# A change to a kernel

A Trainium2 kernel in Tile for eight cores. Each change is traced through the code before it is run; then its result is given, and at the end why.

## The inputs

From the reference program:

~~~python
kernel_name = 'mk_macaron_d1_jaxref_r8_f65872'
~~~

The reference program's inputs, by name, type and shape, before any split over the cores:

~~~text
L0_attn_x: bfloat16 [16, 256, 128]
L0_attn_context: bfloat16 [2, 256, 96]
L0_attn_Wq: bfloat16 [128, 1024]
L0_attn_Wk: bfloat16 [96, 1024]
L0_attn_Wv: bfloat16 [96, 1024]
L0_attn_Wout: bfloat16 [1024, 128]
L0_attn_bout: bfloat16 [128]
L0_ffn_gate_w: bfloat16 [8, 128]
L0_ffn_gate_b: bfloat16 [8]
L0_ffn_expert_bias: bfloat16 [8]
L0_ffn_w1: bfloat16 [8, 128, 512]
L0_ffn_b1: bfloat16 [8, 512]
L0_ffn_w2: bfloat16 [8, 512, 128]
L0_ffn_b2: bfloat16 [8, 128]
~~~

## The kernel

This version passes the check below.

~~~python
from contextlib import ExitStack
from concourse import mybir
import concourse.masks as masks
F32 = mybir.dt.float32
BF16 = mybir.dt.bfloat16
ALU = mybir.AluOpType
ACT = mybir.ActivationFunctionType
AX = mybir.AxisListType
P = 128
D = 128
NCH = 4
NE = 8
NFF = 4
H = 8
NK = 4
C = 96
LOGIT_SCALE = 1.5 * (128 ** -0.5)
GROUPS = [(0, 1), (2, 3)]
VST = 130
LAST = {(1, 2), (3, 2), (5, 2), (7, 2)}
GV = 512 + NK * VST
CORES = ("core_a", "core_b", "hbm")
def input_shard_spec():
    return {
        "L0_attn_x": (CORES, None, None),
        "L0_attn_Wq": (None, CORES),
        "L0_attn_Wk": (None, CORES),
        "L0_attn_Wv": (None, CORES),
        "L0_attn_Wout": (CORES, None),
    }
def kernel(tc, ins, outs):
    nc = tc.nc
    g = lambda k: ins[k][tuple(slice(None) for _ in ins[k].shape)]
    out = outs[0]
    with ExitStack() as st:
        cp = st.enter_context(tc.sbuf_pool(name="const", bufs=1))
        wk = st.enter_context(tc.sbuf_pool(name="work", bufs=2))
        ps = st.enter_context(tc.psum_pool(name="ps", bufs=1))
        def big(shape, dt=F32):
            return ps.tile(shape, dt, name="big", tag="big", bufs=4)
        def yt(shape, dt=F32):
            return ps.tile(shape, dt, name="yt", tag="yt", bufs=2)
        def sm(shape, dt=F32):
            return ps.tile(shape, dt, name="sm", tag="sm", bufs=2)
        x_sb = cp.tile([P, NCH, D], BF16, name="x_sb")
        nc.sync.dma_start(out=x_sb[:], in_=g("L0_attn_x").flatten_outer_dims().rearrange("(p c) d -> p c d", c=NCH))
        w1s = cp.tile([P, NE, 512], BF16, name="w1s")
        w1r = cp.tile([P, NE, 512], BF16, name="w1r")
        w1 = cp.tile([P, NE, 512], BF16, name="w1")
        w2 = cp.tile([P, NE, NFF, D], BF16, name="w2")
        def load_w1(e, n):
            nc.sync.dma_start(out=w1s[1:P, e:e + n, :], in_=g("L0_ffn_w1")[e:e + n, 1:P].rearrange("e d f -> d e f"))
            nc.sync.dma_start(out=w1r[1:P, e:e + n, :], in_=g("L0_ffn_w1")[e:e + n, 0:1].rearrange("e d f -> d e f").broadcast_to([P - 1, n, 512]))
        def load_w2(e, n):
            nc.sync.dma_start(out=w2[:, e:e + n], in_=g("L0_ffn_w2")[e:e + n].rearrange("e (p j) d -> p e j d", j=NFF))
        gw = cp.tile([NE, D], BF16, name="gw")
        nc.scalar.dma_start(out=gw[:], in_=g("L0_ffn_gate_w"))
        nc.scalar.dma_start(out=w1s[0:1, :, :], in_=g("L0_ffn_b1")[None, :, :])
        load_w1(0, 1)
        ctx_n = cp.tile([P, NK, C], BF16, name="ctx_n")
        nc.sync.dma_start(out=ctx_n[:], in_=g("L0_attn_context").flatten_outer_dims().rearrange("(p k) c -> p k c", k=NK))
        wkk = cp.tile([C, D], BF16, name="wkk")
        nc.sync.dma_start(out=wkk[:], in_=g("L0_attn_Wk"))
        load_w2(0, 1)
        wq = cp.tile([P, D], BF16, name="wq")
        nc.sync.dma_start(out=wq[:], in_=g("L0_attn_Wq"))
        load_w1(1, 1)
        load_w2(1, 1)
        wv = cp.tile([C, D], BF16, name="wv")
        nc.sync.dma_start(out=wv[:], in_=g("L0_attn_Wv"))
        wo = cp.tile([P, D], BF16, name="wo")
        nc.sync.dma_start(out=wo[:], in_=g("L0_attn_Wout"))
        for e in (2, 4, 6):
            load_w1(e, 2)
            load_w2(e, 2)
        zer = cp.tile([P, P], BF16, name="zer")
        nc.vector.memset(zer[:], 0.0)
        pre = cp.tile([P, 4], BF16, name="pre")
        nc.scalar.activation(pre[:], zer[:, 0:4], ACT.Exp)
        mhalf = cp.tile([P, NCH], F32, name="mhalf")
        nc.vector.memset(mhalf[:], -0.5)
        ones = cp.tile([P, P], BF16, name="ones")
        nc.vector.memset(ones[:], 1.0)
        nc.vector.memset(w1r[0:1, 0:2, :], 0.0)
        gv = cp.tile([P, GV], BF16, name="gv")
        idb = cp.tile([P, P], BF16, name="idb")
        masks.make_identity(nc, idb[:])
        rank = cp.tile([P, NCH, NE], F32, name="rank")
        nc.gpsimd.iota(rank[:], pattern=[[0, NCH], [-1, NE]], base=NE, channel_multiplier=0, allow_small_or_imprecise_dtypes=True)
        nc.gpsimd.memset(gv[:, 512:].rearrange("p (k v) -> p k v", v=VST)[:, :, 128:130], 1.0)
        gb = cp.tile([P, 2, NE], BF16, name="gb")
        nc.gpsimd.dma_start(out=gb[:, 0, :], in_=g("L0_ffn_gate_b")[None, :].broadcast_to([P, NE]))
        nc.gpsimd.dma_start(out=gb[:, 1, :], in_=g("L0_ffn_expert_bias")[None, :].broadcast_to([P, NE]))
        bo = cp.tile([P, D], BF16, name="bo")
        b2 = cp.tile([NE, D], BF16, name="b2")
        wup = big([P, P])
        for _ in range(24):
            nc.tensor.matmul(wup[:], zer[:], zer[:], start=True, stop=True)
        gb32 = cp.tile([P, NE], F32, name="gb32")
        gwT = cp.tile([P, NE], BF16, name="gwT")
        sgw = cp.tile([P, NE], F32, name="sgw")
        every = cp.tile([P, 8, GV], BF16, name="every")
        def fold_w1(e):
            eng = nc.vector if e in (0, 1, 3) else nc.gpsimd
            eng.tensor_tensor(w1[:, e, :], w1s[:, e, :], w1r[:, e, :], ALU.subtract)
        class Phase:
            pass
        def norm_steps(S, one=False):
            n, cs, x = S.n, S.cs, S.x
            stats = wk.tile([P, n, 6], F32, name="stats")
            mv = wk.tile([P, n, 2], F32, name="mv")
            for i, c in enumerate(cs):
                nc.vector.bn_stats(stats[:, i, :], x[:, c, :])
            for i, c in enumerate(cs):
                nc.vector.bn_aggr(mv[:, i, :], stats[:, i, :])
            ve = wk.tile([P, n], F32, name="ve")
            nc.vector.tensor_scalar(ve[:], mv[:, :, 1], 1e-5, None, ALU.add)
            rs = wk.tile([P, n], F32, name="rs")
            nc.gpsimd.tensor_tensor(rs[:], ve[:], mhalf[:, 0:n], ALU.pow)
            S.mv, S.rs = mv, rs
            yield
            hi = wk.tile([P, n, D], BF16, name="hi")
            f = 1 if one else 0
            if one:
                nc.vector.memset(hi[:, :, 0:1], 1.0)
            for i, c in enumerate(cs):
                nc.vector.tensor_scalar(hi[:, i, f:], x[:, c, f:], mv[:, i, 0:1], rs[:, i:i + 1], ALU.subtract, ALU.mult)
            S.hi = hi
            yield
            S.hiT = wk.tile([P, n * P], BF16, name="hiT")
            t_p = sm([P, n * P], BF16)
            for i in range(n):
                nc.tensor.transpose(t_p[:, i * P:(i + 1) * P], hi[:, i, :], idb[:])
            nc.vector.tensor_copy(S.hiT[:], t_p[:])
            yield
        def pick(S, lg):
            n = S.n
            mx = wk.tile([P, n], F32, name="mx")
            nc.vector.tensor_reduce(mx[:], lg[:], op=ALU.max, axis=AX.X)
            wr = wk.tile([P, n, NE], F32, name="wr")
            for i in range(n):
                nc.vector.scalar_tensor_tensor(wr[:, i, :], lg[:, i, :], mx[:, i:i + 1], rank[:, i, :], ALU.is_ge, ALU.mult)
            wm = wk.tile([P, n], F32, name="wm")
            nc.vector.tensor_reduce(wm[:], wr[:], op=ALU.max, axis=AX.X)
            S.ohh = wk.tile([P, n, NE], F32, name="ohh")
            for i in range(n):
                nc.vector.tensor_scalar(S.ohh[:, i, :], wr[:, i, :], wm[:, i:i + 1], 0.5, ALU.is_equal, ALU.mult)
            S.ohb = wk.tile([P, n, NE], BF16, name="ohb")
            nc.gpsimd.tensor_copy(S.ohb[:], S.ohh[:])
        def gate_raw(S):
            n, cs, x = S.n, S.cs, S.x
            t_p = sm([P, n * P], BF16)
            for i, c in enumerate(cs):
                nc.tensor.transpose(t_p[:, i * P:(i + 1) * P], x[:, c, :], idb[:])
            xT = wk.tile([P, n * P], BF16, name="loT")
            nc.scalar.copy(xT[:], t_p[:])
            yield
            lg_p = sm([P, n, NE])
            for i in range(n):
                nc.tensor.matmul(lg_p[:, i, :], xT[:, i * P:(i + 1) * P], gwT[:], start=True, stop=True)
            nm = wk.tile([P, n], F32, name="nm")
            nc.vector.tensor_scalar(nm[:], S.mv[:, :, 0], -1.0, None, ALU.mult)
            lg = wk.tile([P, n, NE], F32, name="lg")
            for i in range(n):
                nc.vector.scalar_tensor_tensor(lg[:, i, :], sgw[:], nm[:, i:i + 1], lg_p[:, i, :], ALU.mult, ALU.add)
            for i in range(n):
                nc.vector.scalar_tensor_tensor(lg[:, i, :], lg[:, i, :], S.rs[:, i:i + 1], gb32[:], ALU.mult, ALU.add)
            yield
            pick(S, lg)
            yield
        def gate_split(S):
            n, cs, x = S.n, S.cs, S.x
            xn = wk.tile([P, n, D], F32, name="xn")
            for i, c in enumerate(cs):
                nc.gpsimd.tensor_scalar(xn[:, i, :], x[:, c, :], S.mv[:, i, 0:1], S.rs[:, i:i + 1], ALU.subtract, ALU.mult)
            lo = wk.tile([P, n, D], BF16, name="lo")
            nc.gpsimd.tensor_tensor(lo[:], xn[:], S.hi[:], ALU.subtract)
            yield
            yield
            t_p = sm([P, n * P], BF16)
            for i in range(n):
                nc.tensor.transpose(t_p[:, i * P:(i + 1) * P], lo[:, i, :], idb[:])
            loT = wk.tile([P, n * P], BF16, name="loT")
            nc.vector.tensor_copy(loT[:], t_p[:])
            yield
            lg_p = sm([P, n, NE])
            for i in range(n):
                sl = slice(i * P, (i + 1) * P)
                nc.tensor.matmul(lg_p[:, i, :], S.hiT[:, sl], gwT[:], start=True, stop=False)
                nc.tensor.matmul(lg_p[:, i, :], loT[:, sl], gwT[:], start=False, stop=True)
            nc.vector.memset(S.hiT[0:1, :], 1.0)
            lg = wk.tile([P, n, NE], F32, name="lg")
            nc.vector.tensor_tensor(lg[:], lg_p[:], gb32[:, None, :].broadcast_to([P, n, NE]), ALU.add)
            yield
            pick(S, lg)
            yield
        def ffn_phase(x, cs, acc, raw=False, final=None, dve=()):
            S = Phase()
            S.x, S.cs, S.n, S.acc = x, cs, len(cs), acc
            n, N = S.n, S.n * P
            def pro():
                yield from norm_steps(S, one=raw)
                yield from (gate_raw(S) if raw else gate_split(S))
            def bias():
                ot_p = sm([NE, N], BF16)
                for i in range(n):
                    nc.tensor.transpose(ot_p[:, i * P:(i + 1) * P], S.ohb[:, i, :], idb[:])
                ohT = wk.tile([NE, N], BF16, name="ohT")
                nc.scalar.copy(ohT[:], ot_p[:])
                b_p = sm([P, n, D])
                for i in range(n):
                    nc.tensor.matmul(b_p[:, i, :], ohT[:, i * P:(i + 1) * P], b2[:], start=True, stop=True)
                a = acc[:, cs[0]:cs[-1] + 1, :]
                nc.vector.tensor_tensor(a, a, b_p[:], ALU.add)
            def head(e):
                hs = wk.tile([P, NFF, N], BF16, name="hs", bufs=3)
                for jj in range(0, NFF, 2):
                    h_p = big([P, 2, N])
                    for j in (jj, jj + 1):
                        nc.tensor.matmul(h_p[:, j - jj, :], w1[:, e, :].rearrange("d (p j) -> d j p", j=NFF)[:, j, :], S.hiT[:], start=True, stop=True)
                    if (e, jj) in dve:
                        nc.vector.tensor_scalar(hs[:, jj:jj + 2, :], h_p[:], 0.0, None, ALU.max)
                    else:
                        nc.scalar.activation(hs[:, jj:jj + 2, :], h_p[:], ACT.Relu)
                return hs
            def tail(e, hs):
                y_p = yt([P, n, D])
                for i in range(n):
                    for j in range(NFF):
                        nc.tensor.matmul(y_p[:, i, :], hs[:, j, i * P:(i + 1) * P], w2[:, e, j, :], start=(j == 0), stop=(j == NFF - 1))
                for i, c in enumerate(cs):
                    src = x if e == 0 else acc
                    dst = final[:, i * D:(i + 1) * D] if (final is not None and e == NE - 1) else acc[:, c, :]
                    nc.vector.scalar_tensor_tensor(dst, y_p[:, i, :], S.ohh[:, i, e:e + 1], src[:, c, :], ALU.mult, ALU.add)
                if e == 4:
                    bias()
            return pro(), head, tail
        def attn_phase(x, cs, acc):
            S = Phase()
            S.x, S.cs, S.n, S.acc = x, cs, len(cs), acc
            n, N = S.n, S.n * P
            def pro():
                a = slice(cs[0], cs[-1] + 1)
                yield from norm_steps(S)
                nc.gpsimd.tensor_tensor(acc[:, a, :], x[:, a, :], bo[:, None, :].broadcast_to([P, n, D]), ALU.add)
            def head(h):
                ex = wk.tile([P, NK, N], BF16, name="ex", bufs=3)
                for kk in range(0, NK, 2):
                    s_p = big([P, 2, N])
                    for k in (kk, kk + 1):
                        nc.tensor.matmul(s_p[:, k - kk, :], every[:, h, k * P:(k + 1) * P], S.hiT[:], start=True, stop=True)
                    nc.scalar.activation(ex[:, kk:kk + 2, :], s_p[:], ACT.Exp, scale=LOGIT_SCALE)
                return ex
            def tail(h, ex):
                o_p = yt([P, n, 256])
                for i in range(n):
                    for k in range(NK):
                        nc.tensor.matmul(o_p[:, i, 0:129], ex[:, k, i * P:(i + 1) * P], every[:, h, 512 + k * VST:512 + k * VST + 129], start=(k == 0), stop=(k == NK - 1))
                rc = wk.tile([P, n, 1], F32, name="rc")
                nc.vector.reciprocal(rc[:], o_p[:, :, 128:129])
                for i, c in enumerate(cs):
                    nc.vector.scalar_tensor_tensor(acc[:, c, :], o_p[:, i, 0:128], rc[:, i, :], acc[:, c, :], ALU.mult, ALU.add)
            return pro(), head, tail
        def prep():
            t_p = sm([C, NK, P], BF16)
            for k in range(NK):
                nc.tensor.transpose(t_p[:, k, :], ctx_n[:, k, :], idb[:])
            ctxT = cp.tile([C, NK * P], BF16, name="ctxT")
            nc.scalar.copy(ctxT[:], t_p[:].rearrange("c k p -> c (k p)"))
            q_p = sm([P, P], BF16)
            nc.tensor.transpose(q_p[:], wq[:], idb[:])
            wqT = cp.tile([P, P], BF16, name="wqT")
            nc.scalar.copy(wqT[:], q_p[:])
            k_p = big([P, 512])
            nc.tensor.matmul(k_p[:], wkk[:], ctxT[:], start=True, stop=True)
            kT = cp.tile([P, 512], BF16, name="kT")
            nc.scalar.copy(kT[:], k_p[:])
            yield
            nc.vector.tensor_tensor(gb32[:], gb[:, 0, :], gb[:, 1, :], ALU.add)
            g_p = sm([P, NE], BF16)
            nc.tensor.transpose(g_p[:], gw[:], idb[:NE, :NE])
            nc.vector.tensor_copy(gwT[:], g_p[:])
            yield
            s_p = sm([P, NE])
            nc.tensor.matmul(s_p[:], ones[:], gwT[:], start=True, stop=True)
            nc.vector.tensor_copy(sgw[:], s_p[:])
            gg_p = big([P, 512])
            nc.tensor.matmul(gg_p[:], wqT[:], kT[:], start=True, stop=True)
            nc.scalar.copy(gv[:, 0:512], gg_p[:])
            yield
            v_p = big([P, 512])
            nc.tensor.matmul(v_p[:], wv[:], ctxT[:], start=True, stop=True)
            vT = cp.tile([P, 512], BF16, name="vT")
            nc.scalar.copy(vT[:], v_p[:])
            yield
            vo_p = big([P, NK, D])
            for k in range(NK):
                nc.tensor.matmul(vo_p[:, k, :], vT[:, k * P:(k + 1) * P], wo[:], start=True, stop=True)
            nc.vector.tensor_copy(gv[:, 512:].rearrange("p (k v) -> p k v", v=VST)[:, :, 0:128], vo_p[:])
            yield
            nc.gpsimd.dma_start(out=b2[:], in_=g("L0_ffn_b2"))
            nc.gpsimd.dma_start(out=bo[:], in_=g("L0_attn_bout")[None, :].broadcast_to([P, D]))
            with tc.collective(replica_groups=[list(range(8))], shared_outs=[every[:]], sems=1) as cc:
                (recv,) = cc.sems
                cc.remote_dma_broadcast_einops(every[:], gv[:], remote_sem=recv, repeat="R p f -> S p R f")
                cc.wait_inc(recv, 16, acquire=[every[:]])
            yield
        NG = len(GROUPS)
        x1 = [cp.tile([P, NCH, D], F32, name=f"x1_{i}") for i in range(NG)]
        x2 = [cp.tile([P, NCH, D], F32, name=f"x2_{i}") for i in range(NG)]
        x3 = [cp.tile([P, NCH, D], F32, name=f"x3_{i}") for i in range(NG)]
        mine = [cp.tile([P, len(cs) * D], BF16, name=f"mine_{i}") for i, cs in enumerate(GROUPS)]
        full = [cp.tile([P, 8, len(cs) * D], BF16, name=f"full_{i}") for i, cs in enumerate(GROUPS)]
        phases = [ffn_phase(x_sb, cs, x1[i], raw=True) for i, cs in enumerate(GROUPS)]
        phases += [attn_phase(x1[i], cs, x2[i]) for i, cs in enumerate(GROUPS)]
        phases += [ffn_phase(x2[i], cs, x3[i], final=mine[i], dve=LAST if i else ()) for i, cs in enumerate(GROUPS)]
        def advance(gen, k=1):
            for _ in range(k):
                if next(gen, StopIteration) is StopIteration:
                    return
        def exhaust(gen):
            for _ in gen:
                pass
        def chain(*gs):
            for x in gs:
                yield from x
        pr = prep()
        p0 = phases[0][0]
        advance(p0, 1)
        fold_w1(0)
        advance(pr, 1)
        advance(p0, 1)
        advance(pr, 1)
        advance(p0, 1)
        fold_w1(1)
        for e in range(2, NE):
            nc.gpsimd.memset(w1r[0:1, e, :], 0.0)
            fold_w1(e)
        advance(pr, 1)
        advance(p0, 4)
        fill = chain(pr, phases[1][0])
        prev = None
        for pi, (_, head, tail) in enumerate(phases):
            for e in range(8):
                r = head(e)
                if prev is not None:
                    prev[0](*prev[1:])
                prev = (tail, e, r)
                advance(fill, 2 if pi == 0 else 1)
            exhaust(fill)
            fill = phases[pi + 2][0] if pi + 2 < len(phases) else iter(())
        prev[0](*prev[1:])
        ov = out[:, :, :].flatten_outer_dims().rearrange("(r p c) d -> p r c d", r=8, p=P)
        with tc.collective(replica_groups=[list(range(8))], shared_outs=[f[:] for f in full], sems=NG) as cc:
            for i in range(NG):
                cc.remote_dma_broadcast_einops(full[i][:], mine[i][:], remote_sem=cc.sems[i], repeat="R p f -> S p R f")
            for i in range(NG):
                cc.wait_inc(cc.sems[i], 16, acquire=[full[i][:]])
        for i, cs in enumerate(GROUPS):
            nc.sync.dma_start(out=ov[:, :, cs[0]:cs[-1] + 1, :], in_=full[i][:].rearrange("p r (c d) -> p r c d", d=D))
~~~

## The check

Each version is built for the chip and then run in the instruction-level simulator with its race detector on. The run must end, and the outputs must be finite and agree with the reference within bounds. A version can fail by a data race, a semaphore race, a deadlock, NaN or inf, wrong values, a read of memory that it has not written, or a refusal by the build. The simulator fills memory that was never written with NaN and refuses most reads of bytes that still belong to an earlier tile. Tile gives a tile its slot at its first write; tiles of one tag take their slots in the order in which the code first writes them, while other ready work may be reordered; a deadlock over slots is found when the kernel is built.

## Change 1, to the kernel above

~~~diff
--- before.py
+++ after.py
@@ -43,7 +43,8 @@
         def sm(shape, dt=F32):
             return ps.tile(shape, dt, name="sm", tag="sm", bufs=2)
         x_sb = cp.tile([P, NCH, D], BF16, name="x_sb")
-        nc.sync.dma_start(out=x_sb[:], in_=g("L0_attn_x").flatten_outer_dims().rearrange("(p c) d -> p c d", c=NCH))
+        xv = g("L0_attn_x").flatten_outer_dims().rearrange("(p c) d -> p c d", c=NCH)
+        nc.sync.dma_start(out=x_sb[:, 0:2, :], in_=xv[:, 0:2, :])
         w1s = cp.tile([P, NE, 512], BF16, name="w1s")
         w1r = cp.tile([P, NE, 512], BF16, name="w1r")
         w1 = cp.tile([P, NE, 512], BF16, name="w1")
@@ -53,6 +54,8 @@
             nc.sync.dma_start(out=w1r[1:P, e:e + n, :], in_=g("L0_ffn_w1")[e:e + n, 0:1].rearrange("e d f -> d e f").broadcast_to([P - 1, n, 512]))
         def load_w2(e, n):
             nc.sync.dma_start(out=w2[:, e:e + n], in_=g("L0_ffn_w2")[e:e + n].rearrange("e (p j) d -> p e j d", j=NFF))
+        zer = cp.tile([P, P], BF16, name="zer")
+        nc.vector.memset(zer[:], 0.0)
         gw = cp.tile([NE, D], BF16, name="gw")
         nc.scalar.dma_start(out=gw[:], in_=g("L0_ffn_gate_w"))
         nc.scalar.dma_start(out=w1s[0:1, :, :], in_=g("L0_ffn_b1")[None, :, :])
@@ -61,27 +64,34 @@
         nc.sync.dma_start(out=ctx_n[:], in_=g("L0_attn_context").flatten_outer_dims().rearrange("(p k) c -> p k c", k=NK))
         wkk = cp.tile([C, D], BF16, name="wkk")
         nc.sync.dma_start(out=wkk[:], in_=g("L0_attn_Wk"))
+        nc.sync.dma_start(out=w1r[0:1, 1:NE, :].rearrange("p e f -> p (e f)"), in_=zer[0:28, :])
+        load_w1(1, 1)
         load_w2(0, 1)
         wq = cp.tile([P, D], BF16, name="wq")
         nc.sync.dma_start(out=wq[:], in_=g("L0_attn_Wq"))
-        load_w1(1, 1)
+        nc.sync.dma_start(out=x_sb[:, 2:4, :], in_=xv[:, 2:4, :])
+        load_w1(2, 2)
         load_w2(1, 1)
+        load_w2(2, 2)
         wv = cp.tile([C, D], BF16, name="wv")
         nc.sync.dma_start(out=wv[:], in_=g("L0_attn_Wv"))
         wo = cp.tile([P, D], BF16, name="wo")
         nc.sync.dma_start(out=wo[:], in_=g("L0_attn_Wout"))
-        for e in (2, 4, 6):
-            load_w1(e, 2)
-            load_w2(e, 2)
-        zer = cp.tile([P, P], BF16, name="zer")
-        nc.vector.memset(zer[:], 0.0)
+        load_w1(4, 2)
+        load_w2(4, 2)
+        b2 = cp.tile([NE, D], BF16, name="b2")
+        nc.sync.dma_start(out=b2[:], in_=g("L0_ffn_b2"))
+        bo = cp.tile([P, D], BF16, name="bo")
+        nc.sync.dma_start(out=bo[:], in_=g("L0_attn_bout")[None, :].broadcast_to([P, D]))
+        load_w1(6, 2)
+        load_w2(6, 2)
         pre = cp.tile([P, 4], BF16, name="pre")
         nc.scalar.activation(pre[:], zer[:, 0:4], ACT.Exp)
         mhalf = cp.tile([P, NCH], F32, name="mhalf")
         nc.vector.memset(mhalf[:], -0.5)
         ones = cp.tile([P, P], BF16, name="ones")
         nc.vector.memset(ones[:], 1.0)
-        nc.vector.memset(w1r[0:1, 0:2, :], 0.0)
+        nc.vector.memset(w1r[0:1, 0:1, :], 0.0)
         gv = cp.tile([P, GV], BF16, name="gv")
         idb = cp.tile([P, P], BF16, name="idb")
         masks.make_identity(nc, idb[:])
@@ -91,20 +101,16 @@
         gb = cp.tile([P, 2, NE], BF16, name="gb")
         nc.gpsimd.dma_start(out=gb[:, 0, :], in_=g("L0_ffn_gate_b")[None, :].broadcast_to([P, NE]))
         nc.gpsimd.dma_start(out=gb[:, 1, :], in_=g("L0_ffn_expert_bias")[None, :].broadcast_to([P, NE]))
-        bo = cp.tile([P, D], BF16, name="bo")
-        b2 = cp.tile([NE, D], BF16, name="b2")
-        wup = big([P, P])
-        for _ in range(24):
-            nc.tensor.matmul(wup[:], zer[:], zer[:], start=True, stop=True)
         gb32 = cp.tile([P, NE], F32, name="gb32")
         gwT = cp.tile([P, NE], BF16, name="gwT")
         sgw = cp.tile([P, NE], F32, name="sgw")
         every = cp.tile([P, 8, GV], BF16, name="every")
         def fold_w1(e):
-            eng = nc.vector if e in (0, 1, 3) else nc.gpsimd
+            eng = nc.vector if e in (0, 2) else nc.gpsimd
             eng.tensor_tensor(w1[:, e, :], w1s[:, e, :], w1r[:, e, :], ALU.subtract)
         class Phase:
             pass
+        S0 = []
         def norm_steps(S, one=False):
             n, cs, x = S.n, S.cs, S.x
             stats = wk.tile([P, n, 6], F32, name="stats")
@@ -198,9 +204,11 @@
             S = Phase()
             S.x, S.cs, S.n, S.acc = x, cs, len(cs), acc
             n, N = S.n, S.n * P
+            S0.append(S)
             def pro():
                 yield from norm_steps(S, one=raw)
-                yield from (gate_raw(S) if raw else gate_split(S))
+                if not raw or cs[0]:
+                    yield from (gate_raw(S) if raw else gate_split(S))
             def bias():
                 ot_p = sm([NE, N], BF16)
                 for i in range(n):
@@ -261,45 +269,36 @@
                 for i, c in enumerate(cs):
                     nc.vector.scalar_tensor_tensor(acc[:, c, :], o_p[:, i, 0:128], rc[:, i, :], acc[:, c, :], ALU.mult, ALU.add)
             return pro(), head, tail
-        def prep():
+        ctxT = cp.tile([C, NK * P], BF16, name="ctxT")
+        wqT = cp.tile([P, P], BF16, name="wqT")
+        kT = cp.tile([P, 512], BF16, name="kT")
+        vT = cp.tile([P, 512], BF16, name="vT")
+        def prep_T():
             t_p = sm([C, NK, P], BF16)
             for k in range(NK):
                 nc.tensor.transpose(t_p[:, k, :], ctx_n[:, k, :], idb[:])
-            ctxT = cp.tile([C, NK * P], BF16, name="ctxT")
             nc.scalar.copy(ctxT[:], t_p[:].rearrange("c k p -> c (k p)"))
+        def prep():
             q_p = sm([P, P], BF16)
             nc.tensor.transpose(q_p[:], wq[:], idb[:])
-            wqT = cp.tile([P, P], BF16, name="wqT")
             nc.scalar.copy(wqT[:], q_p[:])
             k_p = big([P, 512])
             nc.tensor.matmul(k_p[:], wkk[:], ctxT[:], start=True, stop=True)
-            kT = cp.tile([P, 512], BF16, name="kT")
             nc.scalar.copy(kT[:], k_p[:])
             yield
-            nc.vector.tensor_tensor(gb32[:], gb[:, 0, :], gb[:, 1, :], ALU.add)
-            g_p = sm([P, NE], BF16)
-            nc.tensor.transpose(g_p[:], gw[:], idb[:NE, :NE])
-            nc.vector.tensor_copy(gwT[:], g_p[:])
-            yield
-            s_p = sm([P, NE])
-            nc.tensor.matmul(s_p[:], ones[:], gwT[:], start=True, stop=True)
-            nc.vector.tensor_copy(sgw[:], s_p[:])
             gg_p = big([P, 512])
             nc.tensor.matmul(gg_p[:], wqT[:], kT[:], start=True, stop=True)
             nc.scalar.copy(gv[:, 0:512], gg_p[:])
             yield
             v_p = big([P, 512])
             nc.tensor.matmul(v_p[:], wv[:], ctxT[:], start=True, stop=True)
-            vT = cp.tile([P, 512], BF16, name="vT")
             nc.scalar.copy(vT[:], v_p[:])
             yield
             vo_p = big([P, NK, D])
             for k in range(NK):
                 nc.tensor.matmul(vo_p[:, k, :], vT[:, k * P:(k + 1) * P], wo[:], start=True, stop=True)
-            nc.vector.tensor_copy(gv[:, 512:].rearrange("p (k v) -> p k v", v=VST)[:, :, 0:128], vo_p[:])
-            yield
-            nc.gpsimd.dma_start(out=b2[:], in_=g("L0_ffn_b2"))
-            nc.gpsimd.dma_start(out=bo[:], in_=g("L0_attn_bout")[None, :].broadcast_to([P, D]))
+            nc.scalar.copy(gv[:, 512:].rearrange("p (k v) -> p k v", v=VST)[:, :, 0:128], vo_p[:])
+            yield
             with tc.collective(replica_groups=[list(range(8))], shared_outs=[every[:]], sems=1) as cc:
                 (recv,) = cc.sems
                 cc.remote_dma_broadcast_einops(every[:], gv[:], remote_sem=recv, repeat="R p f -> S p R f")
@@ -324,31 +323,67 @@
         def chain(*gs):
             for x in gs:
                 yield from x
+        E = mybir.EngineType
+        wup = big([P, P])
+        def warm(k):
+            for _ in range(k):
+                nc.tensor.matmul(wup[:], zer[:], zer[:], start=True, stop=True)
         pr = prep()
         p0 = phases[0][0]
-        advance(p0, 1)
-        fold_w1(0)
-        advance(pr, 1)
-        advance(p0, 1)
-        advance(pr, 1)
-        advance(p0, 1)
-        fold_w1(1)
-        for e in range(2, NE):
-            nc.gpsimd.memset(w1r[0:1, e, :], 0.0)
-            fold_w1(e)
-        advance(pr, 1)
-        advance(p0, 4)
-        fill = chain(pr, phases[1][0])
+        p1 = phases[1][0]
+        with tc.manual_schedule(engines={E.PE, E.DVE, E.Activation, E.Pool}):
+            warm(18)
+            advance(p0)
+            g_p = sm([P, NE], BF16)
+            nc.tensor.transpose(g_p[:], gw[:], idb[:NE, :NE])
+            nc.vector.tensor_copy(gwT[:], g_p[:])
+            raw = gate_raw(S0[0])
+            next(raw)
+            warm(4)
+            s_p = sm([P, NE])
+            nc.tensor.matmul(s_p[:], ones[:], gwT[:], start=True, stop=True)
+            nc.vector.tensor_copy(sgw[:], s_p[:])
+            nc.vector.tensor_tensor(gb32[:], gb[:, 0, :], gb[:, 1, :], ALU.add)
+            fold_w1(0)
+            warm(4)
+            prep_T()
+            warm(6)
+            advance(p0)
+            advance(p0)
+            next(raw)
+            fold_w1(1)
+        order = [(0, 0), (0, 1), (0, 2), (0, 3)]
+        for e in range(4, 8):
+            order += [(1, e - 4), (0, e)]
+        order += [(1, e) for e in range(4, 8)]
+        for p in range(2, 6):
+            order += [(p, e) for e in range(8)]
+        fills = {}
+        def at(u, gen, k=1):
+            fills.setdefault(u, []).append((gen, k))
+        at(0, raw)
+        for u in range(4):
+            at(u, p1, 2)
+        for u in range(4, 9):
+            at(u, pr)
+        at(1, pr)
+        for u in range(12, 16):
+            at(u, phases[2][0], 1 if u < 15 else 9)
+        for p in range(3, 6):
+            for k in range(8):
+                at(8 * (p - 1) + k, phases[p][0], 1 if k < 7 else 9)
+        folds = {0: 2, 1: 3, 3: 4, 5: 5, 7: 6, 9: 7}
         prev = None
-        for pi, (_, head, tail) in enumerate(phases):
-            for e in range(8):
-                r = head(e)
-                if prev is not None:
-                    prev[0](*prev[1:])
-                prev = (tail, e, r)
-                advance(fill, 2 if pi == 0 else 1)
-            exhaust(fill)
-            fill = phases[pi + 2][0] if pi + 2 < len(phases) else iter(())
+        for u, (p, e) in enumerate(order):
+            _, head, tail = phases[p]
+            r = head(e)
+            if prev is not None:
+                prev[0](*prev[1:])
+            prev = (tail, e, r)
+            for gen, k in fills.get(u, ()):
+                advance(gen, k)
+            if u in folds:
+                fold_w1(folds[u])
         prev[0](*prev[1:])
         ov = out[:, :, :].flatten_outer_dims().rearrange("(r p c) d -> p r c d", r=8, p=P)
         with tc.collective(replica_groups=[list(range(8))], shared_outs=[f[:] for f in full], sems=NG) as cc:
~~~

### Trace

1. The diff, in order.
 - `x_sb` is loaded in two halves from `xv`: chunks 0:2, then 2:4.
 - `zer` and its memset move up.
 - A sync DMA writes `w1r[0:1, 1:NE, :]` from `zer[0:28, :]`. The DVE memset shrinks to expert 0, and the Pool memsets of row 0 go.
 - Weight loads are reordered; `b2` and `bo` move from the Pool queue to sync.
 - The `wup` warm-up moves down (tag `big`).
 - `fold_w1` uses DVE for experts 0 and 2, Pool for the others.
 - `S0` collects Phase objects; the first raw phase no longer runs `gate_raw` inside `pro`.
 - `prep` loses the ctx transpose (now `prep_T`), the `gwT`/`sgw`/`gb32` work and two DMAs. Its `vo_p` copy moves to ScalarE.
 - A `tc.manual_schedule` block orders PE, DVE, Activation and Pool.
 - `order`, `fills` and `folds` replace the nested phase loop.

2. Zero DMA: does it cover row 0? The destination is 7 × 512 = 3584 bf16 elements in partition 0, viewed as [1, 3584]. The source is 28 × 128 = 3584 elements. The counts agree, and the source takes its partitions from dim 0. `zer` is memset before this line and never rewritten. The two shapes differ, [1, 3584] against [28, 128]; the printed lines do not show whether the builder wants equal shapes or equal counts. The Trainium skill's DMA page describes access patterns split into descriptors and states no equal-shape rule. This stays a residual build risk. The dtypes match, so HWDGE does no cast here.

3. Is all of `w1r` written before the folds? Row 0 of expert 0 comes from the DVE memset, and row 0 of experts 1 to 7 from this DMA. Rows 1 to 127 come from `load_w1` for 0, 1, then pairs 2, 4, 6. Row 0 of `w1s` comes from the scalar DMA. Each fold traces these writes as dependencies, so the removed Pool memsets leave no unwritten byte.

4. `b2` and `bo` on sync: would a cast be needed? HWDGE cannot cast. The kept loads of x, w1, w2, b1, gate_w and the attention weights already go through sync or scalar into BF16 tiles. These sources must therefore be BF16; b2 and bout are not among them, but b1 is a bias of the same layer. A differing dtype for these two is unlikely. Their readers, `bias()` and the attention `pro`, come after the loads.

5. The manual block, engine by engine. `sm` first writes, with two slots: `g_p`, raw `t_p`, `s_p`, ctx `t_p`, hiT `t_p`, `lg_p`.
 - `s_p` needs `g_p` released: the `gwT` copy on DVE comes earlier.
 - ctx `t_p` needs raw `t_p` released: `nc.scalar.copy(xT...)` comes earlier.
 - hiT `t_p` needs `s_p` released: the `sgw` copy is earlier on DVE.
 - `lg_p` needs ctx `t_p` released: the `ctxT` copy is earlier on ACT.

 DVE order is statistics, gwT, sgw, gb32, fold 0, hi, hiT copy, nm, lg. `rs` from Pool needs only `ve` and `mhalf`; fold 1 on Pool is last. Is there a cycle? PE waits for hi, hi waits for fold 0 by queue order, and fold 0 waits only for DMAs and an earlier memset. The zero DMA on sync waits for the `zer` memset, ahead of all of this. No cycle is formed.

6. `wup` takes one `big` slot at `warm(18)` and last writes at `warm(6)`. Nothing else in the block uses `big`, and later heads have all four after its release. Banks stay at 4 + 2 + 2 = 8.

7. Does the first phase still get its gate? `S0[0]` is group 0's Phase, since the list comprehension builds it first. `advance(p0)` runs three times: mv/rs, hi, hiT. `next(raw)` first builds xT, which reads only x; its second call reads `S.mv`, `S.rs`, `sgw`, `gb32` and `gwT`, all written above. `at(0, raw)` runs `pick` after head (0,0). The first tail is emitted at u=1 and reads `S.ohh`: set.

8. Group 1: `at(u, p1, 2)` for u=0..3 gives eight advances against six yields. u=0 makes rs and hi, u=1 hiT and xT, u=2 lg and pick. Head (1,0) is at u=4, its tail at u=5. Both are in time.

9. `prep` steps: u=1 q/k, u=4 gg, u=5 v, u=6 vo, u=7 collective, u=8 end. `ctxT` is written in the manual block. The gv columns 128:130 come from the Pool memset and the rest from gg and vo, so the broadcast source is full. `every` is first read at u=16. The ScalarE copy from PSUM to BF16 in SBUF is a legal operand pair.

10. Folds against heads. Fold 2 is emitted at u=0, head (0,2) at u=2; fold 3 at u=1, head at u=3; fold 4 at u=3, head (0,4) at u=5; fold 5 at u=5, head u=7; fold 6 at u=7, head u=9; fold 7 at u=9, head u=11. Group 1 uses each expert after group 0 does. Every read of `w1[:, e]` follows its write.

11. Interleaving and the `hiT` tag with two slots: could a third tile block? p0's hiT is last read by head (0,7) at u=11 and p1's by head (1,7) at u=15. Phase 2 writes its hiT at u=14, taking p0's slot. Phase 3 reaches hiT at u=18, in p1's slot. Phase 4 starts at u=24, after phase 2's last head at u=23. `ohh` of phases 0 and 1 fills two slots and the next is phase 4's. `hs` has two live tiles of three. No slot is awaited by its own holder.

12. Data across phases: phase 2's statistics at u=12 follow tail (0,7), emitted in the same unit before the fills. Phase 3's at u=16 follow tail (1,7). Phase 4's at u=24 follow tail (2,7). The group-0 bias runs in tail (0,4) at u=6, with `ohb` made at u=0. Attention at u=15 finishes `pro` with nine advances, so `acc` is seeded before tail (2,0). Phase 4 needs eight yields and gets seven plus nine.

13. Names: `g` is not rebound, only `g_p`; the outer `raw` does not shadow `ffn_phase`'s parameter. The moved tiles `ctxT`, `wqT`, `kT` and `vT` keep their sizes, so space hardly changes.

14. Weighing: no certain fault was met. The riskiest new access is the zero DMA into `w1r[0:1, 1:NE, :]`; its equal 3584-element count and the traced dependency into `fold_w1` close its data side. What remains is builder acceptance of its differing shapes and of the manual order, where step 5 shows no cycle. The forecast is a pass.

Verdict before the run: it passes the check (chance of passing: 77 in 100).

### Result

The version passed the check.

## Why change 1 passed

A near version read memory that it had not written, or went out of bounds:

~~~text
concourse.bass_interp.WorkerFailure: Worker process crashed during simulation: 1 (exit code 1), 2 (exit code 1), 3 (exit code 1), 4 (exit code 1), 5 (exit code 1), 6 (exit code 1), 7 (exit code 1), 8 (exit code 1)
Worker 1 raised RuntimeError: Attempt to read data for sbuf tensor b2_161 (id: 26) accessed memory that's uninitialized
(The other workers' errors are in this exception's `raised`, and on stderr.)
~~~

From that version to this one:

~~~diff
--- before.py
+++ after.py
@@ -78,7 +78,12 @@
         wo = cp.tile([P, D], BF16, name="wo")
         nc.sync.dma_start(out=wo[:], in_=g("L0_attn_Wout"))
-        for e in (4, 6):
-            load_w1(e, 2)
-            load_w2(e, 2)
+        load_w1(4, 2)
+        load_w2(4, 2)
+        b2 = cp.tile([NE, D], BF16, name="b2")
+        nc.sync.dma_start(out=b2[:], in_=g("L0_ffn_b2"))
+        bo = cp.tile([P, D], BF16, name="bo")
+        nc.sync.dma_start(out=bo[:], in_=g("L0_attn_bout")[None, :].broadcast_to([P, D]))
+        load_w1(6, 2)
+        load_w2(6, 2)
         pre = cp.tile([P, 4], BF16, name="pre")
         nc.scalar.activation(pre[:], zer[:, 0:4], ACT.Exp)
@@ -97,6 +102,4 @@
         nc.gpsimd.dma_start(out=gb[:, 0, :], in_=g("L0_ffn_gate_b")[None, :].broadcast_to([P, NE]))
         nc.gpsimd.dma_start(out=gb[:, 1, :], in_=g("L0_ffn_expert_bias")[None, :].broadcast_to([P, NE]))
-        bo = cp.tile([P, D], BF16, name="bo")
-        b2 = cp.tile([NE, D], BF16, name="b2")
         gb32 = cp.tile([P, NE], F32, name="gb32")
         gwT = cp.tile([P, NE], BF16, name="gwT")
@@ -297,6 +300,4 @@
             nc.scalar.copy(gv[:, 512:].rearrange("p (k v) -> p k v", v=VST)[:, :, 0:128], vo_p[:])
             yield
-            nc.gpsimd.dma_start(out=b2[:], in_=g("L0_ffn_b2"))
-            nc.gpsimd.dma_start(out=bo[:], in_=g("L0_attn_bout")[None, :].broadcast_to([P, D]))
             with tc.collective(replica_groups=[list(range(8))], shared_outs=[every[:]], sems=1) as cc:
                 (recv,) = cc.sems
~~~

The place where this could most easily have broken is the order of first write and read for `b2`. Change 1's unit order puts the last steps of `prep` after the first `bias()`: tail (0,4) is emitted at u=6, and it runs `nc.tensor.matmul(b_p[:, i, :], ohT[:, i * P:(i + 1) * P], b2[:], start=True, stop=True)`. The collective step of `prep`, where the near version still had `nc.gpsimd.dma_start(out=b2[:], in_=g("L0_ffn_b2"))`, is reached at u=7. A read written in the code before the only write has no earlier write to depend on, so nothing makes it wait. That rule comes from the code's order and the message together: the run stopped with "Attempt to read data for sbuf tensor b2_161 (id: 26) accessed memory that's uninitialized".

The line that keeps this version right is `nc.sync.dma_start(out=b2[:], in_=g("L0_ffn_b2"))`, written among the loads before any phase. The matmul then follows a write and waits for it. The differing lines are just this move, from the Pool queue to sync, and the written-out loop around it; `bo` moves with it, though its first reader, the attention `pro`, comes at u=15, after the old place too.

In the kernel before the change the old place sufficed: two `fill` advances per unit finished `prep` during the early experts of the first phase, before tail 4.

On a chip. No chip run of this version is shown, and a pass in the simulator leaves that open.

The trace in hindsight. The forecast was right, but the decisive place got only half a line: step 4 says of `b2` and `bo` "come after the loads", which is true and is what the near version lacked for `b2`. Step 12 supplies the number, tail (0,4) at u=6, and step 9 the collective at u=7, yet the two were not joined, and step 14 named the zero DMA as riskiest. Step 8's "eight advances against six yields" holds: norm_steps has three yields and gate_raw three. Step 12's "Phase 4 needs eight yields" also holds, three plus five. The result settles step 2's doubt about differing shapes, step 4's guess on dtypes and step 5's manual order, as far as build and simulator go.

To carry over. When a change reorders work units or spreads a producer such as `prep` over later ones, place each consumer's unit against the unit that emits the load of every tile it reads.
